# A change to a kernel

A Trainium2 kernel in raw Bass. Each change is traced through the code before it is run; then its result is given, and at the end why.

## The inputs

The reference program's inputs, by name, type and shape:

~~~text
x: float32 [8, 56, 256]
ctx_1024: float32 [8, 1500, 128]
mask_BxS2_bf1: bool [8, 1500]
L0_xattn_Wq: float32 [256, 2048]
L0_xattn_Wk: float32 [128, 2048]
L0_xattn_Wv: float32 [128, 2048]
L0_xattn_Wo: float32 [2048, 256]
L0_xattn_gq: float32 [128]
L0_xattn_gk: float32 [128]
L0_ffn_w_fc: float32 [1024, 256]
L0_ffn_w_proj: float32 [256, 1024]
L1_xattn_Wq: float32 [256, 2048]
L1_xattn_Wk: float32 [128, 1024]
L1_xattn_Wv: float32 [128, 1024]
L1_xattn_Wo: float32 [2048, 256]
L1_ffn_gate_w: float32 [8, 256]
L1_ffn_w_gate: float32 [8, 256, 176]
L1_ffn_w_up: float32 [8, 256, 176]
L1_ffn_w_down: float32 [8, 176, 256]
L1_ffn_sw_gate: float32 [256, 352]
L1_ffn_sw_up: float32 [256, 352]
L1_ffn_sw_down: float32 [352, 256]
~~~

## The kernel

This version passes the check below. Parts that the changes do not touch are left out, as marked.

~~~python
# ... lines 1 to 3 stand in the diff
ALU = mybir.AluOpType
ACT = mybir.ActivationFunctionType
AX = mybir.AxisListType
F32 = mybir.dt.float32
F16 = mybir.dt.float16
U8 = mybir.dt.uint8
B, SQ, DM = 8, 56, 256
SK, CD = 1500, 128
# ... lines 12 to 18 stand in the diff
HU = 8
QU = HU * SQ
QJ = QU // TP
NU = B * H // HU
SW = KT * QU
# ... lines 24 to 26 left out
IT = 88
# ... lines 28 to 33 stand in the diff
        return
    eng.wait_ge(sem, value)
def build(nc, x, ctx, mask, Wq0, Wk0, Wv0, Wo0, gq, gk, w_fc, w_proj,
          Wq1, Wk1, Wv1, Wo1, gate_w, w_gate, w_up, w_down, sw_gate, sw_up, sw_down, out):
    with ExitStack() as st:
        def sb(name, shape, dt=F32):
            return st.enter_context(nc.sbuf_tensor(name, shape, dt))
        def ps(name, shape, dt=F32):
# ... lines 42 to 73 stand in the diff
        mv = sb("mv", [TP, NT, 2])
        lnv = sb("lnv", [TP, NT])
        lnr = sb("lnr", [TP, NT])
# ... lines 77 to 80 left out
        wsum = sb("wsum", [128, 2])
        gam = sb("gam", [128, 2])
        thr = sb("thr", [128, 2, 2])
        amx = sb("amx", [TP, NT])
# ... lines 85 to 90 stand in the diff
            return (0, 2)[u % 2] if l == 0 else u % 3
        wq_sb = S0[:, 0:KK * H * HD].rearrange("p (k n) -> p k n", k=KK)
        qn = S0[0:TP, 4096:5120]
# ... lines 94 to 108 left out
        wfc_sb = wbuf[:, 0:2048].rearrange("p (o d) -> p o d", o=FO)
        wpj_sb = wbuf[:, 2048:4096].rearrange("p (o d) -> p o d", o=KK)
        t_fc = wbuf[:, 4096:5120].bitcast(F16).rearrange("p (o d) -> p o d", o=FO)
# ... lines 112 to 118 stand in the diff
        zT = S1[:, 3584:3584 + 896].bitcast(F16).rearrange("p (l k t) -> p l k t", l=2, k=KK)
        hbuf = qk_flat.bitcast(F32)[0:TP, 0:NT * FF] \
# ... lines 121 to 134 left out
        rsm = moe[0:TP, 8532:8536]
# ... lines 136 to 142 stand in the diff
        pk = ps("pk", [128, 2, 1024])
        praw = ps("praw", [128, 2, 512])
        pA = ps("pA", [128, 512])
        pB = ps("pB", [128, 512])
# ... lines 147 to 152 stand in the diff
        ld_ctx = [sem(f"ld_ctx{b}") for b in range(B)]
# ... lines 154 to 156 left out
        idz, consts, chain, pchain = sem("idz"), sem("consts"), sem("chain"), sem("pchain")
# ... lines 158 to 163 stand in the diff
                                                                sem("qn_ready"), sem("qT_ps"), sem("qT_ready"))
        qk_ps, qk_hi, qk_lo = sem("qk_ps"), sem("qk_hi"), sem("qk_lo")
        k_ps, k_sq, k_red, k_var, k_rstd = sem("k_ps"), sem("k_sq"), sem("k_red"), sem("k_var"), sem("k_rstd")
        k_ln, k_r0, k_newton = sem("k_ln"), sem("k_r0"), sem("k_newton")
        mask_ready, mbias_ready, ctx_masked = sem("mask_ready"), sem("mbias_ready"), sem("ctx_masked")
        class Attn:
            def __init__(self, l):
                self.raw = sem(f"raw{l}")
                self.score = sem(f"score{l}")
                self.mstep = sem(f"mstep{l}")
                self.maccT = sem(f"maccT{l}")
                self.mcol = sem(f"mcol{l}")
                self.mbc = sem(f"mbc{l}")
# ... lines 177 to 186 stand in the diff
                self.y = sem(f"y{l}")
                self.x = sem(f"x{l}")
        at = [Attn(0), Attn(1)]
        wabs, wsum_ps, gam_ready, tern, ternT_ps, ternT = (sem("wabs"), sem("wsum_ps"), sem("gam_ready"),
# ... lines 191 to 194 left out
        gwT_ps, gwT_ready, lg_ps, lg_sub, lg_exp, comb_ready = (sem("gwT_ps"), sem("gwT_ready"), sem("lg_ps"),
# ... lines 196 to 202 stand in the diff
            xv = x.rearrange("b s d -> (b s) d").rearrange("(j p) d -> p j d", p=TP)
# ... lines 204 to 235 stand in the diff
                sp.dma_start(wg_sb[:, e], w_gate[e].rearrange("(k p) i -> p k i", p=128)).then_inc(ld_moe, 16)
                sp.dma_start(wu_sb[:, e], w_up[e].rearrange("(k p) i -> p k i", p=128)).then_inc(ld_moe, 16)
# ... lines 238 to 244 stand in the diff
            wait(sp, ye_used, NT * (E + 1))
            sp.dma_start(ov, x_sb[:, :, :]).then_inc(stored, 16)
            sp.wait_ge(stored, 16)
        @block.gpsimd
        def _(pool):
            pool.memset(ident[:, :], 0.0).then_inc(idz, 1)
            pool.memset(ident16[:, :], 0.0).then_inc(idz, 1)
            pool.wait_ge(idz, 2)
            for m in (ident, ident16):
# ... lines 254 to 261 stand in the diff
            ln_pow(0)
# ... lines 263 to 298 stand in the diff
            pool.affine_select(out=tri, in_=tri, compare_op=ALU.is_gt, fill=0.0, base=0,
                               pattern=[[1, E], [-1, E]], channel_multiplier=0).then_inc(tri_ready, 1)
            ln_pow(5)
        @block.tensor
        def _(pe):
            def transpose(out_, in_, idn):
                k = in_.shape[0]
                return pe.transpose(out_, in_, idn[0:k, 0:k])
            def stream_T(n, ready, count):
                wait(pe, ready, count)
                for k in range(KK):
# ... lines 310 to 316 stand in the diff
                for i in range(4):
                    h = 4 * q + i
                    mm = transpose(bank[q % 2][:, i * 128:(i + 1) * 128], wk_sb[:, h * 128:(h + 1) * 128], ident)
                mm.then_inc(wkT_ps, 1)
            def context_T(b):
                pe.wait_ge(ld_ctx[b], 16)
                for q in range(3):
# ... lines 324 to 330 stand in the diff
                for i in range(HU):
# ... lines 332 to 369 left out
            def keys(b, g, before=None):
                u = 2 * b + g
                for t in range(KT):
                    if before:
                        before(t)
                    wait(pe, k_sq, u * KT + t - 1)
                    for n in range(2):
                        o = pk[0:KP, t % 2, n * 512:(n + 1) * 512]
                        c0 = g * 1024 + n * 512
                        for i, (lc, lw) in enumerate(((0, 0), (0, 1), (1, 0))):
                            mm = pe.matmul(o, ctxT[:, lc, b, t, :], wk16[:, lw, c0:c0 + 512],
                                           start=(i == 0), stop=(i == 2))
                    mm.then_inc(k_ps, 1)
# ... lines 383 to 392 left out
            def max_T(l, u):
                a = at[l]
                pe.wait_ge(a.mstep, (KT - 1) * (u + 1))
                for j in range(QJ):
                    mm = transpose(pA[0:TP, j * KP:(j + 1) * KP], macc[:, j * TP:(j + 1) * TP], ident)
                mm.then_inc(a.maccT, 1)
            def max_spread(l, u):
# ... lines 400 to 468 stand in the diff
                pe.wait_ge(ld_wvo[l], 32)
                for h in range(H + 1):
# ... lines 471 to 477 left out
                    if h > 0:
# ... lines 479 to 485 left out
                        if h == H:
# ... lines 487 to 494 stand in the diff
            for q in range(8):
# ... lines 496 to 553 left out
                fold(1, g)
            pe.wait_ge(qk_lo, 2 * H)
# ... lines 556 to 587 stand in the diff
                mm = transpose(pA[:, k * E:(k + 1) * E], gw_sb[:, k * 128:(k + 1) * 128], ident)
            mm.then_inc(gwT_ps, 1)
            pe.wait_ge(at[1].x, NT)
# ... lines 591 to 622 left out
        def _(act):
# ... lines 624 to 636 left out
            def fold_hi(l, g):
                for i in range(HU):
                    n = l * H + g * HU + i
                    act.wait_ge(qk_ps, n + 1)
                    act.activation(qk[:, :, g, 0, i * SQ:(i + 1) * SQ],
                                   fold_bank(l, n).rearrange("p (b q) -> p b q", b=B),
                                   ACT.Copy).then_inc(qk_hi, 1)
            for g in range(2):
                for j in range(NT):
                    i = g * NT + j
                    act.wait_ge(q_ps, i + 1)
# ... lines 648 to 653 stand in the diff
                        if g == 1 and j == 0 and n == 0:
                            act.wait_ge(qk_ps, HU)
                        pt = pA if n == 0 else pB
                        act.activation(qT[0][:, 4 * n:4 * n + 4, j * TP:(j + 1) * TP],
                                       pt[:, 0:4 * TP].rearrange("p (h t) -> p h t", h=4),
                                       ACT.Copy).then_inc(qT_ready, 1)
                if g == 0:
                    fold_hi(0, 0)
            def square(u, t):
# ... lines 663 to 680 stand in the diff
                act.wait_ge(k_ln, u + 1)
                act.activation(krstd[:, :, :], ktmp[:, :, :], ACT.Exp, scale=-0.5).then_inc(k_r0, 1)
            act.wait_ge(wkT_ps, 4)
            act.wait_ge(wk_lo, 1)
# ... lines 685 to 702 stand in the diff
                step0(0, g, g)
            with act.Fori(1, B - 1) as b:
                for g in range(2):
                    step0(b, g, None)
# ... lines 707 to 716 stand in the diff
                    act.wait_ge(a.oT_ps, h + 1)
                    act.activation(oT[l][:, h % 2, :], praw[:, h % 2, 0:TOK], ACT.Copy).then_inc(a.oT, 1)
# ... lines 719 to 738 left out
            for g in range(2):
                for i in range(HU):
# ... lines 741 to 744 left out
                    act.activation(qT[1][:, i, :], bank[m % 2][:, 0:TOK], ACT.Copy).then_inc(qT_ready, 1)
                fold_hi(1, g)
            def step1(b, g, mb, slot, n):
# ... lines 748 to 775 stand in the diff
                act.activation(xnT[:, k, :], bank[2 + k][:, 0:TOK], ACT.Copy).then_inc(xnT_ready, 1)
            act.wait_ge(lg_sub, 1)
            act.activation(ex, lg, ACT.Exp).then_inc(lg_exp, 1)
# ... lines 779 to 783 left out
        def _(dve):
# ... lines 785 to 832 left out
            for g in range(2):
                for j in range(NT):
# ... lines 835 to 841 left out
                    dve.tensor_tensor(qn.rearrange("p (h d) -> p h d", h=HU),
                                      pk[0:TP, i % 2, :].rearrange("p (h d) -> p h d", h=HU),
                                      qrstd[:, :].unsqueeze(2).broadcast_to([TP, HU, HD]),
                                      ALU.mult).then_inc(qn_ready, 1)
                if g == 0:
                    fold_lo(0, 0)
# ... lines 848 to 854 stand in the diff
                dve.tensor_reduce(ssq[:, t, :], sq[0:KP, t % 2, :].rearrange("p (h d) -> p h d", h=HU),
                                  AX.X, ALU.add).then_inc(k_red, 1)
            def key_var(u):
                dve.wait_ge(k_red, KT * (u + 1))
                dve.tensor_scalar(ssq[:, :, :], ssq[:, :, :], 1.0 / 256.0, HD * 1e-5, ALU.mult,
                                  ALU.add).then_inc(k_var, 1)
# ... lines 861 to 870 left out
            def max_col(l, u):
                a = at[l]
                dve.wait_ge(a.maccT, u + 1)
                dve.tensor_reduce(mcol[:, :], pA[0:TP, 0:QJ * KP].rearrange("p (j s) -> p j s", j=QJ), AX.X,
                                  ALU.max).then_inc(a.mcol, 1)
            def subtract(l, u, slot, c):
# ... lines 877 to 898 stand in the diff
                dve.scalar_tensor_tensor(out=t, in0=r0, scalar=-0.5, in1=r0, op0=ALU.mult,
                                         op1=ALU.mult).then_inc(k_newton, 1)
                dve.wait_ge(k_newton, 2 * u + 1)
                dve.tensor_tensor(t, t, v, ALU.mult).then_inc(k_newton, 1)
# ... lines 903 to 910 left out
            def step0(b, g, n):
                a, u = at[0], 2 * b + g
                s = tiles(slot_of(0, g)).rearrange("p t (h q) -> p t h q", h=HU)
                dve.wait_ge(k_rstd, u + 1)
# ... lines 915 to 927 stand in the diff
# ... lines 928 to 932 left out
                for t in range(m, KT):
# ... lines 934 to 942 stand in the diff
            with dve.Fori(1, B - 1) as b:
                for g in range(2):
# ... lines 945 to 952 stand in the diff
                    dve.tensor_tensor(x_sb[:, j, :], bank[j][0:TP, 0:DM], x_sb[:, j, :],
                                      ALU.add).then_inc(at[l].x, 1)
                dve.wait_ge(at[l].x, NT)
            dve.wait_ge(wsum_ps, 1)
# ... lines 957 to 1022 left out
            for q in range(2):
                dve.wait_ge(wkT_ps, 5 + q)
                dve.tensor_copy(wkT[1][:, 4 * q:4 * q + 4, :],
                                (pA if q == 0 else pB)[:, :].rearrange("p (h c) -> p h c", h=4)).then_inc(wkT_ready, 1)
            normalise(4, x_sb, xn, 1e-5, xn_ready)
            for g in range(2):
# ... lines 1029 to 1054 stand in the diff
            dve.tensor_copy(gwT, pA[:, 0:KK * E].rearrange("p (k e) -> p k e", k=KK)).then_inc(gwT_ready, 1)
# ... lines 1056 to 1058 left out
            dve.tensor_tensor(lg, pl, rmx.unsqueeze(2).broadcast_to([TP, NT, E]), ALU.subtract).then_inc(lg_sub, 1)
# ... lines 1060 to 1111 left out
~~~

## The check

Each version is built for the chip and then run in the instruction-level simulator with its race detector on. The run must end, and the outputs must be finite and agree with the reference within bounds. A version can fail by a data race, a semaphore race, a deadlock, NaN or inf, wrong values, a read of memory that it has not written, or a refusal by the build. The simulator fills memory that was never written with NaN and refuses most reads of bytes that still belong to an earlier tile.

## Change 1, to the kernel above

~~~diff
--- before.py
+++ after.py
@@ -1,3 +1,4 @@
+import math
 from contextlib import ExitStack
 import concourse.bass as bass
 from concourse import mybir
@@ -12,7 +13,6 @@
 H, HD = 16, 128
 KV1 = 8
 KP, KT = 125, 12
-CW = CD + 1
 NT, TP = 4, 112
 TOK = NT * TP
 KK = DM // 128
@@ -28,6 +28,10 @@
 NHT = E * EI // IT
 NST = 2 * EI // IT
 EXPG = 3
+NC = KT // EXPG
+CH = EXPG * QU
+NSC = 2
+SHIFT = 11 * math.log(2.0)
 NEG = -1.0e30
 def wait(eng, sem, value):
     if isinstance(value, int) and value <= 0:
@@ -42,32 +46,38 @@
             return st.enter_context(nc.psum_tensor(name, shape, dt))
         def sem(name):
             return st.enter_context(nc.semaphore(name))
-        ctx_flat = sb("ctx_sb", [128, B * KT * CW])[:, :]
-        ctx_sb = ctx_flat.rearrange("p (b t c) -> p b t c", b=B, t=KT)
+        ctx_flat = sb("ctx16", [128, B * 2 * KT * CD], F16)[:, :]
+        ctx16 = ctx_flat.rearrange("p (b l t c) -> p b l t c", b=B, l=2, t=KT)
         ctxT_flat = sb("ctxT", [128, 2 * B * KT * KP], F16)[:, :]
         ctxT = ctxT_flat.rearrange("p (l b t n) -> p l b t n", l=2, b=B, t=KT)
         S_flat = sb("S", [128, 2 * SW])[:, :]
         S = S_flat.rearrange("p (r n) -> p r n", r=2)
         qk_flat = sb("qk", [128, B * 2 * 2 * QU], F16)[:, :]
-        qk = qk_flat.rearrange("p (b g l n) -> p b g l n", b=B, g=2, l=2)
-        acT = qk_flat.bitcast(F32).rearrange("p (b g n) -> p b g n", b=B, g=2)
+        qk = qk_flat.rearrange("p (g b l n) -> p b g l n", b=B, g=2, l=2)
+        acT = qk_flat.bitcast(F32).rearrange("p (g b n) -> p b g n", b=B, g=2)
+        stage = qk_flat.bitcast(F32)[:, B * QU:B * QU + 2 * KT * CD].rearrange("p (r t c) -> p r t c", r=2, t=KT)
         wbuf = sb("wbuf", [128, 6144])
         x_sb = sb("x_sb", [TP, NT, DM])
-        xn = sb("xn", [TP, NT, DM])
+        xn_flat = sb("xn", [128, NT * DM])[:, :]
+        xn = xn_flat[0:TP].rearrange("p (j d) -> p j d", j=NT)
         xnT = sb("xnT", [128, KK, TOK])
         ident = sb("ident", [128, 128])
         ident16 = sb("ident16", [128, 128], F16)
+        ones = sb("ones", [128, 128])
+        ones16 = sb("ones16", [128, 128], F16)
         macc = sb("macc", [KP, QU])
         msp = sb("msp", [KP, QU])
         mcol = sb("mcol", [TP, QJ])
-        acn = xn[:, 0:2, :].rearrange("p j d -> p (j d)").rearrange("p (j c) -> p j c", c=CD)
-        rden = sb("rden", [TP, QJ])
-        ssq = sb("ssq", [KP, KT, HU])
-        krstd = sb("krstd", [KP, KT, HU])
-        ktmp = sb("ktmp", [KP, KT, HU])
+        dacc = xn_flat[0:KP, 0:QU]
+        rden = xn_flat[:, QU:2 * QU]
+        ssq, krstd, ktmp = [t.rearrange("p (t h) -> p t h", t=KT) for t in (
+            xnT[0:KP, :, :].rearrange("p k n -> p (k n)")[:, CH // 2:CH // 2 + KT * HU],
+            xnT[0:KP, :, :].rearrange("p k n -> p (k n)")[:, CH // 2 + KT * HU:CH // 2 + 2 * KT * HU],
+            wbuf[0:KP, SW + CH // 2:SW + CH // 2 + KT * HU])]
         mask_u8 = sb("mask_u8", [KP, B, KT], U8)
         mask_f = sb("mask_f", [KP, B, KT])
-        half_bias = sb("half_bias", [KP, B, KT])
+        half_bias = sb("half_bias", [KP, B + 3, KT])
+        shift = sb("shift", [128, 1])
         mbias = sb("mbias", [KP, 3, KT])
         mhalf = sb("mhalf", [128, 1])
         stats = sb("stats", [TP, NT, 2, 6])
@@ -85,6 +95,13 @@
         namx = sb("namx", [TP, NT])
         S0, S1 = S[:, 0, :], S[:, 1, :]
         slots = [S0, S1, wbuf[:, 0:SW]]
+        p_hi = [wbuf[0:KP, SW:SW + CH // 2].bitcast(F16).rearrange("p (t n) -> p t n", t=EXPG),
+                xnT[0:KP, :, :].rearrange("p k n -> p (k n)")[:, 0:CH // 2].bitcast(F16)
+                .rearrange("p (t n) -> p t n", t=EXPG)]
+        def chunk(slot, c):
+            return slots[slot][0:KP, c * CH:(c + 1) * CH].rearrange("p (t n) -> p t n", t=EXPG)
+        def p_lo(slot, c):
+            return slots[slot][0:KP, c * CH:c * CH + CH // 2].bitcast(F16).rearrange("p (t n) -> p t n", t=EXPG)
         def tiles(slot):
             return slots[slot][0:KP].rearrange("p (t n) -> p t n", t=KT)
         def slot_of(l, u):
@@ -112,7 +129,6 @@
         t_pj = wbuf[:, 5120:6144].bitcast(F16).rearrange("p (o d) -> p o d", o=KK)
         tneg = S0[:, 2944:3968].bitcast(F16)
         wabs_out = S0[:, 3968:4992].bitcast(F16)
-        ones = S0[:, 4992:5120]
         fcT = wbuf[:, 0:1024].bitcast(F16).rearrange("p (k n) -> p k n", k=KK)
         pjT = wbuf[:, 1024:2048].bitcast(F16).rearrange("p (o n) -> p o n", o=FO)
         hT16 = S1[:, 0:3584].bitcast(F16).rearrange("p (l o t) -> p l o t", l=2, o=FO)
@@ -136,7 +152,7 @@
         gt = moe[0:TP, 8600:8856].rearrange("p (j a b) -> p j a b", j=NT, a=E)
         eq = moe[0:TP, 8856:9112].rearrange("p (j a b) -> p j a b", j=NT, a=E)
         tri = moe[0:TP, 9112:9176].rearrange("p (a b) -> p a b", a=E)
-        wd_sb = ctx_flat[0:IT, 0:(NHT + NST) * DM] \
+        wd_sb = ctx_flat.bitcast(F32)[0:IT, 0:(NHT + NST) * DM] \
             .rearrange("p (n d) -> p n d", d=DM)
         hT = S_flat[0:IT, 0:(NHT + NST) * TOK] \
             .rearrange("p (n t) -> p n t", t=TOK)
@@ -147,6 +163,9 @@
         pA16 = pA[:, :].bitcast(F16)
         pB16 = pB[:, :].bitcast(F16)
         bank = [pk[:, 0, 0:512], pk[:, 0, 512:1024], pk[:, 1, 0:512], pk[:, 1, 512:1024]]
+        PV0, DEN0 = pB[:, 0:QU], pA[:, 0:QU]
+        def banks1(g):
+            return bank[g][:, 0:QU], bank[2 + g][:, 0:QU]
         def fold_bank(l, n):
             return (praw[:, n % 2, :] if l == 0 or n % 4 < 2 else (pA, pB)[n % 2][:, :])[:, 0:TOK]
         ld_x, ld_g, ld_wk, ld_wq, ld_mask = sem("ld_x"), sem("ld_g"), sem("ld_wk"), sem("ld_wq"), sem("ld_mask")
@@ -158,6 +177,7 @@
         ln_var, ln_rstd, xn_ready, xnT_ps, xnT_ready = (sem("ln_var"), sem("ln_rstd"), sem("xn_ready"),
                                                         sem("xnT_ps"), sem("xnT_ready"))
         ctxT_ps, ctxT_hi, ctxT_lo = sem("ctxT_ps"), sem("ctxT_hi"), sem("ctxT_lo")
+        ctx_hi, ctx_lo = sem("ctx_hi"), sem("ctx_lo")
         wk_hi, wk_lo, wkT_ps, wkT_ready, g_ready = (sem("wk_hi"), sem("wk_lo"), sem("wkT_ps"),
                                                     sem("wkT_ready"), sem("g_ready"))
         q_ps, q_sq, q_var, q_rstd, qn_ready, qT_ps, qT_ready = (sem("q_ps"), sem("q_sq"), sem("q_var"), sem("q_rstd"),
@@ -177,10 +197,11 @@
                 self.msp = sem(f"msp{l}")
                 self.sub = sem(f"sub{l}")
                 self.exp = sem(f"exp{l}")
+                self.hi = sem(f"hi{l}")
+                self.dsum = sem(f"dsum{l}")
+                self.lo = sem(f"lo{l}")
                 self.pv = sem(f"pv{l}")
                 self.rden = sem(f"rden{l}")
-                self.acn = sem(f"acn{l}")
-                self.acTps = sem(f"acTps{l}")
                 self.ac = sem(f"ac{l}")
                 self.oT_ps = sem(f"oT_ps{l}")
                 self.oT = sem(f"oT{l}")
@@ -196,7 +217,7 @@
             sem("lg_sub"), sem("lg_exp"), sem("comb_ready"))
         gu_ps, silu, moeh, ye_ps, ye_used, tri_ready = (sem("gu_ps"), sem("silu"), sem("moeh"), sem("ye_ps"),
                                                        sem("ye_used"), sem("tri_ready"))
-        ones_ready, stored = sem("ones_ready"), sem("stored")
+        stored = sem("stored")
         block = st.enter_context(nc.Block())
         @block.sync
         def _(sp):
@@ -204,32 +225,35 @@
             cv = ctx.rearrange("b (p t) c -> p b t c", t=KT)
             sp.dma_start(x_sb[:, :, :], xv).then_inc(ld_x, 16)
             sp.dma_start(wk_sb, Wk0).then_inc(ld_wk, 16)
-            sp.dma_start(ctx_sb[0:KP, 0, :, 0:CD], cv[:, 0]).then_inc(ld_ctx[0], 16)
+            sp.dma_start(stage[0:KP, 0], cv[:, 0]).then_inc(ld_ctx[0], 16)
             sp.dma_start(wq_sb, Wq0.rearrange("(k p) n -> p k n", p=128)).then_inc(ld_wq, 16)
             sp.dma_start(g2[:, 0:1], gq.rearrange("(d a) -> d a", a=1)).then_inc(ld_g, 16)
             sp.dma_start(g2[:, 1:2], gk.rearrange("(d a) -> d a", a=1)).then_inc(ld_g, 16)
-            for b in range(1, B):
-                sp.dma_start(ctx_sb[0:KP, b, :, 0:CD], cv[:, b]).then_inc(ld_ctx[b], 16)
+            sp.dma_start(stage[0:KP, 1], cv[:, 1]).then_inc(ld_ctx[1], 16)
             sp.dma_start(mask_u8[:, :, :], mask.rearrange("b (p t) -> p b t", t=KT)).then_inc(ld_mask, 16)
+            for b in range(2, B):
+                wait(sp, ctxT_ps, 3 * (b - 1))
+                wait(sp, ctx_lo, b - 1)
+                sp.dma_start(stage[0:KP, b % 2], cv[:, b]).then_inc(ld_ctx[b], 16)
             wait(sp, k_ps, NU * KT)
             wait(sp, k_red, NU * KT)
             sp.dma_start(wv_sb, Wv0.rearrange("c (h d) -> c h d", h=H)).then_inc(ld_wvo[0], 16)
             wo0_v = Wo0.rearrange("(h d) n -> d h n", h=H)
             sp.dma_start(wo_lo, wo0_v[:, 0:HU, :]).then_inc(ld_wvo[0], 16)
-            wait(sp, at[0].pv, 2 * (NU - 1))
+            wait(sp, at[0].pv, NC * (NU - 1))
             sp.dma_start(wo_hi[0], wo0_v[:, HU:H, :]).then_inc(ld_wo_hi[0], 16)
-            wait(sp, at[0].pv, 2 * NU)
+            wait(sp, at[0].pv, NC * NU)
             sp.dma_start(wfc_sb, w_fc.rearrange("(o p) d -> p o d", p=128)).then_inc(ld_ffn, 16)
             sp.dma_start(wpj_sb, w_proj.rearrange("(o p) d -> p o d", p=128)).then_inc(ld_ffn, 16)
             wait(sp, at[0].y, 1)
             wait(sp, tern, 2)
             sp.dma_start(wk1_sb, Wk1).then_inc(ld_wk1, 16)
             sp.dma_start(wq_sb, Wq1.rearrange("(k p) n -> p k n", p=128)).then_inc(ld_wq1, 16)
-            wait(sp, at[1].pv, 2 * (NU - 2))
+            wait(sp, at[1].pv, NC * (NU - 2))
             sp.dma_start(wv_sb[:, 0:KV1, :], Wv1.rearrange("c (h d) -> c h d", h=KV1)).then_inc(ld_wvo[1], 16)
             wo1_v = Wo1.rearrange("(h d) n -> d h n", h=H)
             sp.dma_start(wo_lo, wo1_v[:, 0:HU, :]).then_inc(ld_wvo[1], 16)
-            wait(sp, at[1].pv, 2 * (NU - 1))
+            wait(sp, at[1].pv, NC * (NU - 1))
             sp.dma_start(wo_hi[1], wo1_v[:, HU:H, :]).then_inc(ld_wo_hi[1], 16)
             wait(sp, at[1].raw, NU * KT)
             for e in range(E):
@@ -238,7 +262,7 @@
             sp.dma_start(sg_sb, sw_gate.rearrange("(k p) i -> p k i", p=128)).then_inc(ld_moe, 16)
             sp.dma_start(su_sb, sw_up.rearrange("(k p) i -> p k i", p=128)).then_inc(ld_moe, 16)
             sp.dma_start(gw_sb, gate_w).then_inc(ld_moe, 16)
-            wait(sp, at[1].pv, 2 * NU)
+            wait(sp, at[1].pv, NC * NU)
             sp.dma_start(wd_sb[:, 0:NHT, :], w_down.rearrange("e (a p) d -> p (e a) d", p=IT)).then_inc(ld_wd, 16)
             sp.dma_start(wd_sb[:, NHT:NHT + NST, :], sw_down.rearrange("(a p) d -> p a d", p=IT)).then_inc(ld_wd, 16)
             ov = out.rearrange("b s d -> (b s) d").rearrange("(j p) d -> p j d", p=TP)
@@ -254,8 +278,11 @@
                 pool.affine_select(out=m[:, :], in_=m[:, :], compare_op=ALU.not_equal, fill=1.0, base=0,
                                    pattern=[[-1, 128]], channel_multiplier=1).then_inc(consts, 1)
             pool.memset(mhalf[:, :], -0.5).then_inc(consts, 1)
-            pool.memset(ctx_sb[0:KP, :, :, CD:CW], 1.0).then_inc(consts, 1)
-            pool.wait_ge(consts, 4)
+            pool.memset(ones[:, :], 1.0).then_inc(consts, 1)
+            pool.memset(ones16[:, :], 1.0).then_inc(consts, 1)
+            pool.memset(shift[:, :], SHIFT).then_inc(consts, 1)
+            pool.memset(half_bias[:, B:B + 3, :], 0.0).then_inc(consts, 1)
+            pool.wait_ge(consts, 7)
             def ln_pow(n):
                 pool.wait_ge(ln_var, n + 1)
                 pool.tensor_tensor(lnr[:, :], lnv[:, :], mhalf[0:TP, :].broadcast_to([TP, NT]), ALU.pow).then_inc(ln_rstd, 1)
@@ -263,36 +290,79 @@
             for i in range(2 * NT):
                 pool.wait_ge(q_var, i + 1)
                 pool.tensor_tensor(qrstd[:, :], qvar[:, :], mhalf[0:TP, :].broadcast_to([TP, HU]), ALU.pow).then_inc(q_rstd, 1)
-            def subtract0(u, slot):
-                a = at[0]
-                pool.wait_ge(a.msp, u + 1)
-                for c in range(KT // EXPG):
-                    s = tiles(slot)[:, c * EXPG:(c + 1) * EXPG, :]
-                    pool.tensor_tensor(s, s, msp[:, :].unsqueeze(1).broadcast_to([KP, EXPG, QU]),
-                                       ALU.subtract).then_inc(a.sub, 1)
-            def batch1(b, mb, first):
-                if not first:
-                    pool.wait_ge(at[1].score, 2 * KT * (b - 2) + 1)
+                pool.wait_ge(ctx_hi, i + 1)
+                pool.tensor_tensor(ctx16[0:KP, i, 1], stage[0:KP, i % 2], ctx16[0:KP, i, 0],
+                                   ALU.subtract).then_inc(ctx_lo, 1)
+            def subtract0(u, slot, c):
+                pool.tensor_tensor(chunk(slot, c), chunk(slot, c),
+                                   msp[:, :].unsqueeze(1).broadcast_to([KP, EXPG, QU]),
+                                   ALU.subtract).then_inc(at[0].sub, 1)
+            def sum_weights(l, u, slot, c, first):
+                a, s = at[l], chunk(slot, c)
+                pool.wait_ge(a.exp, NC * u + c + 1)
+                steps = (NSC * EXPG - 1) * u
+                for t in range(EXPG):
+                    i = c * EXPG + t
+                    if i == 0:
+                        continue
+                    if i == 1:
+                        if not first:
+                            pool.wait_ge(a.pv, NC * u - (0 if l == 0 else NC - 1 - NSC))
+                    else:
+                        pool.wait_ge(a.dsum, steps + i - 1)
+                    pool.tensor_tensor(dacc, s[:, 0, :] if i == 1 else dacc, s[:, t, :], ALU.add).then_inc(a.dsum, 1)
+            def low_halves(l, u, slot, c):
+                a = at[l]
+                pool.wait_ge(a.hi, NC * u + c + 1)
+                if c < NSC:
+                    pool.wait_ge(a.dsum, (NSC * EXPG - 1) * u + c * EXPG + EXPG - 1)
+                pool.tensor_tensor(p_lo(slot, c), chunk(slot, c), p_hi[c % 2], ALU.subtract).then_inc(a.lo, 1)
+            def unit0(u, slot, first):
+                pool.wait_ge(at[0].msp, u + 1)
+                subtract0(u, slot, 0)
+                for c in range(NC):
+                    if c + 1 < NC:
+                        subtract0(u, slot, c + 1)
+                    if c < NSC:
+                        sum_weights(0, u, slot, c, first)
+                    low_halves(0, u, slot, c)
+            for g in range(2):
+                unit0(g, slot_of(0, g), g == 0)
+            with pool.Fori(1, B) as b:
+                for g in range(2):
+                    unit0(2 * b + g, slot_of(0, g), False)
+            pool.wait_ge(at[0].pv, NC * NU)
+            pool.wait_ge(mask_ready, 2)
+            def mask_context(b):
+                for l in range(2):
+                    pool.tensor_tensor(ctx16[0:KP, b, l], ctx16[0:KP, b, l],
+                                       mask_f[:, b, :].unsqueeze(2).broadcast_to([KP, KT, CD]),
+                                       ALU.mult).then_inc(ctx_masked, 1)
+            with pool.Fori(0, 5) as b:
+                mask_context(b)
+            for n in range(1, 5):
+                ln_pow(n)
+            with pool.Fori(5, B) as b:
+                mask_context(b)
+            def mask_bias(b, mb):
                 pool.tensor_tensor(mbias[:, mb, :], half_bias[:, b, :], half_bias[:, b, :],
                                    ALU.add).then_inc(mbias_ready, 1)
-                pool.tensor_tensor(ctx_sb[0:KP, b, :, :], ctx_sb[0:KP, b, :, :],
-                                   mask_f[:, b, :].unsqueeze(2).broadcast_to([KP, KT, CW]),
-                                   ALU.mult).then_inc(ctx_masked, 1)
-            for g in range(2):
-                subtract0(g, slot_of(0, g))
-            with pool.Fori(1, B) as b:
-                for g in range(2):
-                    subtract0(2 * b + g, slot_of(0, g))
-            wait(pool, at[0].pv, 2 * (NU - 1))
-            pool.memset(ones, 1.0).then_inc(ones_ready, 1)
-            for n in range(1, 5):
-                ln_pow(n)
-            pool.wait_ge(mask_ready, 2)
-            for b in range(2):
-                batch1(b, b, True)
+            def unit1(b, g, mb, slot, first=False):
+                u = 2 * b + g
+                for c in range(NC):
+                    if c < NSC:
+                        sum_weights(1, u, slot, c, first)
+                    low_halves(1, u, slot, c)
+                if g == 1:
+                    pool.wait_ge(at[1].score, KT * (u + 1))
+                    mask_bias(b + 3, mb)
+            for b in range(3):
+                mask_bias(b, b)
+            for u in range(4):
+                unit1(u // 2, u % 2, u // 2, slot_of(1, u), u == 0)
             with pool.Fori(0, 2) as i:
-                for k in range(3):
-                    batch1(3 * i + 2 + k, (2 + k) % 3, False)
+                for k in range(6):
+                    unit1(3 * i + 2 + k // 2, k % 2, (2 + k // 2) % 3, slot_of(1, 4 + k))
             pool.wait_ge(at[1].raw, NU * KT)
             pool.memset(tri, 1.0).then_inc(pchain, 1)
             pool.wait_ge(pchain, 1)
@@ -310,7 +380,7 @@
                     for j in range(NT):
                         mm = transpose(bank[2 + k][:, j * TP:(j + 1) * TP], xn[:, j, k * 128:(k + 1) * 128], ident)
                     mm.then_inc(xnT_ps, 1)
-            pe.wait_ge(consts, 4)
+            pe.wait_ge(consts, 7)
             pe.wait_ge(ld_wk, 16)
             for q in range(4):
                 wait(pe, wkT_ready, q - 1)
@@ -324,7 +394,7 @@
                     n = 3 * b + q
                     wait(pe, ctxT_lo, n - 1)
                     for i in range(4):
-                        mm = transpose(praw[:, n % 2, i * KP:(i + 1) * KP], ctx_sb[0:KP, b, 4 * q + i, 0:CD], ident)
+                        mm = transpose(praw[:, n % 2, i * KP:(i + 1) * KP], stage[0:KP, b % 2, 4 * q + i, :], ident)
                     mm.then_inc(ctxT_ps, 1)
             stream_T(0, xn_ready, NT)
             def fold(l, g):
@@ -400,69 +470,84 @@
                 a = at[l]
                 pe.wait_ge(a.mcol, u + 1)
                 for j in range(QJ):
-                    mm = pe.transpose(pA[0:KP, j * TP:(j + 1) * TP], mcol[:, j:j + 1].broadcast_to([TP, KP]),
+                    mm = pe.transpose((pA, pB)[l][0:KP, j * TP:(j + 1) * TP], mcol[:, j:j + 1].broadcast_to([TP, KP]),
                                       ident[0:TP, 0:TP])
                 mm.then_inc(a.mbc, 1)
-            def attend(l, b, g, slot, outs, between=None):
+            def weights(l, slot, c, den, stop):
+                for t in range(EXPG):
+                    pe.matmul(den, ones16[0:KP, :], p_hi[c % 2][:, t, :], start=False, stop=False)
+                    mm = pe.matmul(den, ones16[0:KP, :], p_lo(slot, c)[:, t, :], start=False,
+                                   stop=stop and t == EXPG - 1)
+                return mm
+            def attend(l, b, g, slot, c, pv, den, last=False):
                 a, u = at[l], 2 * b + g
-                s = tiles(slot)
-                for c in range(2):
-                    if l == 0 and c == 0:
-                        wait(pe, a.msp, u + 1)
-                    if l == 0 and c == 1:
-                        wait(pe, a.ac, u)
-                    if l == 1:
-                        wait(pe, a.acn, 2 * u + c - 1)
-                    for j in range(2):
-                        for t in range(KT):
-                            if c == 0 and j == 0 and t % EXPG == 0:
-                                pe.wait_ge(a.exp, u * (KT // EXPG) + t // EXPG + 1)
-                            q = 2 * c + j
-                            mm = pe.matmul(outs[c][0:TP, j * CW:(j + 1) * CW], s[:, t, q * TP:(q + 1) * TP],
-                                           ctx_sb[0:KP, b, t, :], start=(t == 0), stop=(t == KT - 1))
-                    mm.then_inc(a.pv, 1)
-                    if c == 0 and between:
-                        between()
-            def attended_T(l, u):
-                a = at[l]
-                pe.wait_ge(a.acn, 2 * u + 2)
-                wait(pe, a.ac, u)
-                for j in range(QJ):
-                    mm = transpose(pB[:, j * TP:(j + 1) * TP], acn[:, j, :], ident)
-                mm.then_inc(a.acTps, 1)
+                if c == 0:
+                    wait(pe, a.ac, u - l)
+                pe.wait_ge(a.hi, NC * u + c + 1)
+                for t in range(EXPG):
+                    for lc in range(2):
+                        pe.matmul(pv, ctx16[0:KP, b, lc, EXPG * c + t, :], p_hi[c % 2][:, t, :],
+                                  start=(c == 0 and t == 0 and lc == 0), stop=False)
+                pe.wait_ge(a.lo, NC * u + c + 1)
+                for t in range(EXPG):
+                    mm = pe.matmul(pv, ctx16[0:KP, b, 0, EXPG * c + t, :], p_lo(slot, c)[:, t, :],
+                                   start=False, stop=(c == NC - 1 and t == EXPG - 1))
+                if c == (NC - 1 if l == 0 else NSC):
+                    if l == 0:
+                        wait(pe, a.msp, (NU if last else u + 2))
+                    pe.wait_ge(a.dsum, (NSC * EXPG - 1) * (u + 1))
+                    pe.matmul(den, ones[0:KP, :], dacc, start=True, stop=False)
+                if l == 1 and c >= NSC:
+                    mm = weights(l, slot, c, den, c == NC - 1)
+                if l == 0 and c == NC - 1:
+                    for d in range(NSC, NC):
+                        mm = weights(l, slot, d, den, d == NC - 1)
+                mm.then_inc(a.pv, 1)
             pe.wait_ge(wk_lo, 1)
             pe.wait_ge(qn_ready, 2 * NT)
             keys(0, 0)
             pe.wait_ge(qT_ready, 4 * NT)
             fold(0, 1)
             pe.wait_ge(qk_lo, H)
+            pe.wait_ge(ctx_lo, B)
             def step0(b, g, n):
                 u = 2 * b + g
+                bp, gp = (b, 0) if g == 1 else (b - 1, 1)
                 def in_scores(t):
                     if t == 3 and n != 0:
                         max_spread(0, u - 1)
-                    if t == 8 and n not in (0, 1):
-                        attended_T(0, u - 2)
+                    if t == 7 and n not in (0, 1):
+                        attend(0, b - 1, g, slot_of(0, g), NC - 1, PV0, DEN0)
+                def in_keys(t):
+                    if t in (4, 9) and n != 0:
+                        attend(0, bp, gp, slot_of(0, gp), t // 5, PV0, DEN0)
                 scores(0, b, g, in_scores)
                 if n != -1:
                     bn, gn = (b, 1) if g == 0 else (b + 1, 0)
-                    keys(bn, gn)
+                    keys(bn, gn, in_keys)
+                else:
+                    in_keys(4)
+                    in_keys(9)
                 if n != 0:
-                    bp, gp = (b, 0) if g == 1 else (b - 1, 1)
-                    attend(0, bp, gp, slot_of(0, gp), (pA, pB))
-                    pe.wait_ge(at[0].acn, 2 * u - 1)
+                    attend(0, bp, gp, slot_of(0, gp), 2, PV0, DEN0)
+                    if n != 1:
+                        pe.wait_ge(at[0].rden, u - 1)
                 max_T(0, u)
             for g in range(2):
                 step0(0, g, g)
             with pe.Fori(1, B - 1) as b:
+                nc.disable_value_cache = True
                 for g in range(2):
                     step0(b, g, None)
+                nc.disable_value_cache = False
             step0(B - 1, 0, None)
             step0(B - 1, 1, -1)
             max_spread(0, NU - 1)
-            attended_T(0, NU - 2)
-            attend(0, B - 1, 1, slot_of(0, 1), (pA, pB))
-            attended_T(0, NU - 1)
+            attend(0, B - 1, 0, slot_of(0, 0), NC - 1, PV0, DEN0)
+            for c in range(NC):
+                if c == NC - 1:
+                    pe.wait_ge(at[0].rden, NU - 1)
+                attend(0, B - 1, 1, slot_of(0, 1), c, PV0, DEN0, last=True)
             def project(l):
                 a = at[l]
                 pe.wait_ge(a.ac, NU)
@@ -487,8 +572,7 @@
                             mm.then_inc(a.y, 1)
                     if l == 0 and h == HU:
                         pe.wait_ge(wabs, 2)
-                        pe.wait_ge(ones_ready, 1)
-                        pe.matmul(pA[:, 0:2], ones, wsum[:, :], start=True, stop=True).then_inc(wsum_ps, 1)
+                        pe.matmul(pA[:, 0:2], ones[:, :], wsum[:, :], start=True, stop=True).then_inc(wsum_ps, 1)
             project(0)
             pe.wait_ge(gam_ready, 1)
             pe.wait_ge(tern, 2)
@@ -556,32 +640,32 @@
             def step1(b, g, slot, n):
                 u = 2 * b + g
                 def in_scores(t):
-                    if t == 3 and n >= 1:
+                    if t == 2 and n >= 1:
+                        max_T(1, u - 1)
+                    if t == 5 and n >= 1:
+                        if n >= 2:
+                            pe.wait_ge(at[1].sub, NC * (u - 1))
                         max_spread(1, u - 1)
-                    if t == 8 and n >= 3:
-                        attended_T(1, u - 3)
+                    if t > 0 and t % EXPG == 0 and n >= 2:
+                        attend(1, b - 1, g, (slot + 1) % 3, t // EXPG - 1, *banks1(g))
                 scores(1, b, g, in_scores)
-                def between():
-                    if n >= 1:
-                        pe.wait_ge(at[1].sub, 4 * u)
-                    max_T(1, u)
                 if n >= 2:
-                    pe.wait_ge(ctx_masked, b)
-                    attend(1, b - 1, g, (slot + 1) % 3, (bank[0], bank[1]), between)
-                else:
-                    between()
+                    attend(1, b - 1, g, (slot + 1) % 3, NC - 1, *banks1(g))
             for u in range(4):
                 step1(u // 2, u % 2, slot_of(1, u), u)
             with pe.Fori(0, 2) as i:
+                nc.disable_value_cache = True
                 for k in range(6):
                     step1(3 * i + 2 + k // 2, k % 2, slot_of(1, 4 + k), 9)
-            max_spread(1, NU - 1)
-            attended_T(1, NU - 3)
-            pe.wait_ge(ctx_masked, B)
-            attend(1, B - 1, 0, slot_of(1, NU - 2), (bank[0], bank[1]))
-            attended_T(1, NU - 2)
-            attend(1, B - 1, 1, slot_of(1, NU - 1), (bank[0], bank[1]))
-            attended_T(1, NU - 1)
+                nc.disable_value_cache = False
+            max_T(1, NU - 1)
+            for c in range(NC):
+                attend(1, B - 1, 0, slot_of(1, NU - 2), c, *banks1(0))
+                if c == 0:
+                    pe.wait_ge(at[1].sub, NC * (NU - 1))
+                    max_spread(1, NU - 1)
+            for c in range(NC):
+                attend(1, B - 1, 1, slot_of(1, NU - 1), c, *banks1(1))
             project(1)
             pe.wait_ge(ld_moe, 16 * (2 * E + 3))
             for k in range(KK):
@@ -648,6 +732,7 @@
                     wait(act, q_var, i)
                     act.activation(qsq, pk[0:TP, i % 2, :], ACT.Square).then_inc(q_sq, 1)
                     context_hi(i)
+                    act.activation(ctx16[0:KP, i, 0], stage[0:KP, i % 2], ACT.Copy).then_inc(ctx_hi, 1)
                     for n in range(2):
                         m = 2 * i + n
                         act.wait_ge(qT_ps, m + 1)
@@ -663,18 +748,17 @@
                 act.wait_ge(k_ps, u * KT + t + 1)
                 wait(act, k_red, u * KT + t - 1)
                 act.activation(sq[0:KP, t % 2, :], pk[0:KP, t % 2, :], ACT.Square).then_inc(k_sq, 1)
-            def exps(l, u, slot, c):
+            def exps(l, u, slot, c, first=False):
                 a = at[l]
-                act.wait_ge(a.sub, u * (KT // EXPG) + c + 1)
-                s = slots[slot][0:KP, c * EXPG * QU:(c + 1) * EXPG * QU]
-                act.activation(s, s, ACT.Exp).then_inc(a.exp, 1)
+                act.wait_ge(a.sub, u * NC + c + 1)
+                act.activation(chunk(slot, c), chunk(slot, c), ACT.Exp, bias=shift[0:KP, :]).then_inc(a.exp, 1)
+                if not first or c > 1:
+                    act.wait_ge(a.pv, NC * u + (max(0, c - 1) if l == 0 else c - 1))
+                act.wait_ge(a.exp, u * NC + c + 1)
+                act.activation(p_hi[c % 2], chunk(slot, c), ACT.Copy).then_inc(a.hi, 1)
             def copy_max(u):
                 act.wait_ge(at[0].mbc, u + 1)
                 act.activation(msp[:, :], pA[0:KP, 0:QU], ACT.Copy).then_inc(at[0].msp, 1)
-            def store_ac(l, b, g):
-                a, u = at[l], 2 * b + g
-                act.wait_ge(a.acTps, u + 1)
-                act.activation(acT[:, b, g, :], pB[:, 0:QU], ACT.Copy).then_inc(a.ac, 1)
             def key_r0(u):
                 act.wait_ge(k_var, u + 1)
                 act.activation(ktmp[:, :, :], ssq[:, :, :], ACT.Ln).then_inc(k_ln, 1)
@@ -685,18 +769,21 @@
             for t in range(KT):
                 square(0, t)
             key_r0(0)
+            act.wait_ge(ctx_lo, B)
             fold_hi(0, 1)
             def step0(b, g, n):
                 u = 2 * b + g
+                def exps0(c):
+                    if n != 0:
+                        exps(0, u - 1, slot_of(0, 1 - g), c, n == 1)
                 if n != 0:
                     copy_max(u - 1)
-                if n not in (0, 1):
-                    store_ac(0, b - 1, g)
+                exps0(0)
                 for t in range(KT):
                     if n != -1:
                         square(u + 1, t)
-                    if n != 0 and t % 3 == 2:
-                        exps(0, u - 1, slot_of(0, 1 - g), t // 3)
+                    if t in (1, 6, 10):
+                        exps0((1, 6, 10).index(t) + 1)
                 if n != -1:
                     key_r0(u + 1)
             for g in range(2):
@@ -707,10 +794,8 @@
             step0(B - 1, 0, None)
             step0(B - 1, 1, -1)
             copy_max(NU - 1)
-            store_ac(0, B - 1, 0)
-            for c in range(KT // EXPG):
+            for c in range(NC):
                 exps(0, NU - 1, slot_of(0, 1), c)
-            store_ac(0, B - 1, 1)
             def project(l):
                 a = at[l]
                 for h in range(H):
@@ -748,28 +833,27 @@
                 a, u = at[1], 2 * b + g
                 if g == 0:
                     act.wait_ge(mbias_ready, b + 1)
-                if n >= 3:
-                    act.wait_ge(a.pv, 2 * (u - 2))
                 for t in range(KT):
+                    if n >= 3 and t % EXPG == 0:
+                        act.wait_ge(a.pv, NC * (u - 3) + t // EXPG + 1)
                     act.wait_ge(a.raw, u * KT + t + 1)
                     act.activation(tiles(slot)[:, t, :], praw[0:KP, t % 2, 0:QU], ACT.Identity,
                                    bias=mbias[:, mb, t:t + 1], scale=float(HD) ** -0.5).then_inc(a.score, 1)
-                if n >= 3:
-                    bp, gp = (b - 1, 0) if g == 1 else (b - 2, 1)
-                    store_ac(1, bp, gp)
-                if n >= 1:
-                    for c in range(KT // EXPG):
-                        exps(1, u - 1, (slot + 2) % 3, c)
+                    if t % EXPG == EXPG - 1:
+                        c = t // EXPG
+                        if c < NC - 1 and n >= 2:
+                            exps(1, u - 2, (slot + 1) % 3, c + 1, n == 2)
+                        if c == NC - 1 and n >= 1:
+                            exps(1, u - 1, (slot + 2) % 3, 0, n == 1)
             for u in range(4):
                 step1(u // 2, u % 2, u // 2, slot_of(1, u), u)
             with act.Fori(0, 2) as i:
                 for k in range(6):
                     step1(3 * i + 2 + k // 2, k % 2, (2 + k // 2) % 3, slot_of(1, 4 + k), 9)
-            store_ac(1, B - 2, 1)
-            for c in range(KT // EXPG):
+            for c in range(1, NC):
+                exps(1, NU - 2, slot_of(1, NU - 2), c)
+            for c in range(NC):
                 exps(1, NU - 1, slot_of(1, NU - 1), c)
-            store_ac(1, B - 1, 0)
-            store_ac(1, B - 1, 1)
             project(1)
             for k in range(KK):
                 act.wait_ge(xnT_ps, 3 * KK + k + 1)
@@ -848,7 +932,7 @@
             dve.wait_ge(ld_mask, 16)
             dve.tensor_copy(mask_f[:, :, :], mask_u8[:, :, :]).then_inc(mask_ready, 1)
             dve.wait_ge(mask_ready, 1)
-            dve.tensor_scalar(half_bias[:, :, :], mask_f[:, :, :], -NEG / 2, NEG / 2, ALU.mult,
+            dve.tensor_scalar(half_bias[:, 0:B, :], mask_f[:, :, :], -NEG / 2, NEG / 2, ALU.mult,
                               ALU.add).then_inc(mask_ready, 1)
             def key_sum(u, t):
                 dve.wait_ge(k_sq, u * KT + t + 1)
@@ -877,22 +961,17 @@
                 a = at[l]
                 if c == 0:
                     dve.wait_ge(a.mbc, u + 1)
-                s = tiles(slot)[:, c * EXPG:(c + 1) * EXPG, :]
-                dve.tensor_tensor(s, s, pA[0:KP, 0:QU].unsqueeze(1).broadcast_to([KP, EXPG, QU]),
+                s = chunk(slot, c)
+                dve.tensor_tensor(s, s, pB[0:KP, 0:QU].unsqueeze(1).broadcast_to([KP, EXPG, QU]),
                                   ALU.subtract).then_inc(a.sub, 1)
-            def finish(l, u, outs, c):
-                a = at[l]
-                dve.wait_ge(a.pv, 2 * u + c + 1)
-                v = outs[c][0:TP, 0:2 * CW].rearrange("p (j c) -> p j c", j=2)
-                if c == 0:
-                    wait(dve, a.acTps, u)
-                r = rden[:, 2 * c:2 * c + 2]
-                dve.tensor_scalar(r, v[:, :, CD], 1e-30, None, ALU.max).then_inc(a.rden, 1)
-                dve.wait_ge(a.rden, 4 * u + 2 * c + 1)
-                dve.reciprocal(r, r).then_inc(a.rden, 1)
-                dve.wait_ge(a.rden, 4 * u + 2 * c + 2)
-                dve.tensor_tensor(acn[:, 2 * c:2 * c + 2, :], v[:, :, 0:CD],
-                                  r.unsqueeze(2).broadcast_to([TP, 2, CD]), ALU.mult).then_inc(a.acn, 1)
+            def finish(l, b, g, pv, den):
+                a, u = at[l], 2 * b + g
+                dve.wait_ge(a.pv, NC * (u + 1))
+                if isinstance(u, int):
+                    wait(dve, a.ac, u)
+                dve.reciprocal(rden, den).then_inc(a.rden, 1)
+                dve.wait_ge(a.rden, u + 1)
+                dve.tensor_tensor(acT[:, b, g, :], pv, rden, ALU.mult).then_inc(a.ac, 1)
             def key_newton(u):
                 r0, t, v = krstd[:, :, :], ktmp[:, :, :], ssq[:, :, :]
                 dve.wait_ge(k_r0, u + 1)
@@ -915,13 +994,15 @@
                 if n == 0:
                     dve.wait_ge(qT_ps, 4 * NT)
                     dve.wait_ge(qk_ps, H)
-                if n not in (0, 1):
-                    dve.wait_ge(a.pv, 2 * (u - 1))
                 for t in range(KT):
+                    if n not in (0, 1) and t % EXPG == 0 and t // EXPG < NC - 1:
+                        dve.wait_ge(a.pv, NC * (u - 2) + (t // EXPG + 1 if t // EXPG < NSC else NC))
                     dve.wait_ge(a.raw, u * KT + t + 1)
                     dve.tensor_tensor(s[:, t, :, :], praw[0:KP, t % 2, 0:QU].rearrange("p (h q) -> p h q", h=HU),
                                       krstd[:, t, :].unsqueeze(2).broadcast_to([KP, HU, SQ]),
                                       ALU.mult).then_inc(a.score, 1)
+                if n not in (0, 1):
+                    finish(0, b - 1, g, PV0, DEN0)
                 m = 1
                 if n != -1:
                     for t in range(KT):
@@ -934,9 +1015,6 @@
                     max_step(0, u, slot_of(0, g), t)
                 if n != -1:
                     key_newton(u + 1)
-                if n != 0:
-                    finish(0, u - 1, (pA, pB), 0)
-                    finish(0, u - 1, (pA, pB), 1)
                 max_col(0, u)
             for g in range(2):
                 step0(0, g, g)
@@ -945,8 +1023,8 @@
                     step0(b, g, None)
             step0(B - 1, 0, None)
             step0(B - 1, 1, -1)
-            for c in range(2):
-                finish(0, NU - 1, (pA, pB), c)
+            for g in range(2):
+                finish(0, B - 1, g, PV0, DEN0)
             def residual(l):
                 dve.wait_ge(at[l].y, 1)
                 for j in range(NT):
@@ -1029,26 +1107,29 @@
                 fold_lo(1, g)
             def step1(b, g, slot, n):
                 u = 2 * b + g
-                subs = list(range(KT // EXPG)) if n >= 1 else []
+                if n >= 2:
+                    subtract(1, u - 2, (slot + 1) % 3, NC - 1)
+                if n >= 1:
+                    max_col(1, u - 1)
                 for t in range(1, KT):
                     max_step(1, u, slot, t)
-                    if t >= 4 and t % 2 == 0 and subs:
-                        subtract(1, u - 1, (slot + 2) % 3, subs.pop(0))
-                if n >= 2:
-                    finish(1, u - 2, (bank[0], bank[1]), 0)
-                max_col(1, u)
-                if n >= 2:
-                    finish(1, u - 2, (bank[0], bank[1]), 1)
+                    if t == 2 and n >= 3:
+                        bf, gf = (b - 1, 0) if g == 1 else (b - 2, 1)
+                        finish(1, bf, gf, *banks1(gf))
+                    if t in (4, 7, 10) and n >= 1:
+                        subtract(1, u - 1, (slot + 2) % 3, t // EXPG - 1)
             for u in range(4):
                 step1(u // 2, u % 2, slot_of(1, u), u)
             with dve.Fori(0, 2) as i:
                 for k in range(6):
                     step1(3 * i + 2 + k // 2, k % 2, slot_of(1, 4 + k), 9)
-            for c in range(KT // EXPG):
+            subtract(1, NU - 2, slot_of(1, NU - 2), NC - 1)
+            max_col(1, NU - 1)
+            finish(1, B - 2, 1, *banks1(1))
+            for c in range(NC):
                 subtract(1, NU - 1, slot_of(1, NU - 1), c)
-            for u in (NU - 2, NU - 1):
-                for c in range(2):
-                    finish(1, u, (bank[0], bank[1]), c)
+            for g in range(2):
+                finish(1, B - 1, g, *banks1(g))
             residual(1)
             normalise(5, x_sb, xn, 1e-5, xn_ready)
             dve.wait_ge(gwT_ps, 1)
~~~

### Trace

1. Hunks, in order.
- Constants: `CW` goes; `NC`=4, `CH`=1344, `NSC`=2 and `SHIFT` come.
- Buffers: `ctx16` (F16 high/low), `stage` inside `qk`, `ones`, `ones16`, `dacc` and `rden` in `xn_flat`, `ssq`/`krstd` in the tail of `xnT`, `ktmp` in the tail of `wbuf`, `half_bias` with B+3 rows, `shift`, and `p_hi`/`p_lo`.
- PSUM: layer 0 uses `pB` for values and `pA` for denominators. Layer 1 uses `bank[g]` and `bank[2+g]`.
- Semaphores: `ctx_hi`, `ctx_lo`, `hi`, `dsum`, `lo` are new; `acn`, `acTps`, `ones_ready` go. `pv` now counts 4 per unit.
- SP: context is staged in two buffers.
- Pool: context low parts, `unit0`, masking, `unit1`.
- PE: `weights`, `attend` by chunk. ACT: `exps` also makes the high half. DVE: `finish` is two operations on [128,448].

2. Extents. QU=448, SW=5376. `stage` covers floats 3584 to 6656 of 7168, all in the g=1 half. `p_hi[0]` is `wbuf` 5376..6048 and `ktmp` 6048..6144, exactly the end. `p_hi[1]` is `xnT` 0..672, then `ssq` to 768 and `krstd` to 864, of 896. `dacc` and `rden` use 896 of 1024. Context memory falls by 384 bytes per partition, the key statistics by 1152; `ones` and `ones16` add 768, `half_bias` 144. SBUF use falls overall.

3. Could a stage refill overtake a reader? For b=2, SP waits `ctxT_ps`≥3 (all three groups of transposes of b=0) and `ctx_lo`≥1, which follows `ctx_hi`. For b=7 it waits 18 and 6, completing b=5. Closed. The g=1 half of `qk` is written by `fold_hi(0, 1)` after ACT waits `ctx_lo`≥8. PE waits the same count before `step0`.

4. Constants. PE waits `consts`≥7: two selects, `mhalf`, `ones`, `ones16`, `shift`, `half_bias` make seven. ACT's read of `shift` follows `a.sub`, which in layer 0 comes from Pool after its own wait for 7. DVE writes rows 0..7 of `half_bias`, Pool rows 8..10, and the last `mask_bias(b + 3, mb)` reads row 10.

5. Partial sum counts. Additions for i=1..5 give 5 `dsum` per unit. i=2 waits steps+1, i=3 steps+2. `low_halves` waits 2 for c=0 and 5 for c=1, so the fp32 weights are summed before `p_lo` overwrites them. Chunks 2 and 3 enter through `weights`. All twelve key tiles enter the denominator once. Is `dacc` overwritten before PE reads it? Layer 0 waits `pv`≥4u; layer 1 waits 4u-1, the third chunk of unit u-1, where its `dacc` matmul stands. Closed.

6. Layer 0, middle step u=4. DVE tile 0 waits `pv`≥9, tile 3 waits 10, tile 6 waits 12. The twelfth increment is `attend` c=3 of unit 2, placed by PE at t=7. Does t=6 in DVE deadlock against it? PE at t=7 needs at most the score of tile 5, with two `praw` halves, and tile 5 waits only `pv`≥10. That attend also needs `msp`≥4, and ACT does `copy_max(3)` first in its step. It can run, so tile 6 proceeds.

7. Same step, keys. ACT makes `hi` of unit 3 c=0 after `pv`≥12. PE at key tile 4 attends c=0 after `ac`≥3, from DVE's finish of unit 2, which stands before the key sums. ACT c=1 follows square 1; c=2 follows square 6 and needs `pv`≥13, given at key tile 4; c=3 follows square 10 and needs 14, given at key tile 9. No cycle.

8. `pA` in layer 0 carries transposed maxima, spread maxima and the denominator. The denominator starts after `wait(pe, a.msp, u + 2)`, so ACT has read the spread. `max_T(0, 4)` waits `rden`≥3, so DVE has read unit 2's denominator. At u=1 the missing `rden` wait is harmless: attend c=2 waits `lo`, which follows `msp`≥1. In the tail, attend of unit 14 c=3 waits `msp`≥16, given by `copy_max(NU - 1)`; unit 15 c=3 waits `rden`≥15. Closed.

9. Layer 1, u=4. ACT tile 0 waits `pv`≥5, tile 9 waits 8; unit 1 finished at the end of PE step 3. After tile 2 ACT makes unit 2 c=1, after tile 5 c=2 (needs `pv`≥9, PE t=3), after tile 8 c=3 (needs 10, PE t=6), after tile 11 unit 3 c=0 (needs 11, PE t=9). DVE supplies the last subtract of unit 2 at the start of step 4. No cycle. At n=2, `first` skips c=1's wait and c=2 waits `pv`≥1, given at PE t=3.

10. Layer 1 PSUM. `max_spread(1, 3)` writes `pB` after `sub`≥12, so unit 2's reads are over. `max_T` writes `pA` after an earlier `mcol` wait. Attend of unit 2 waits `ac`≥1, so unit 0 has left `bank[0]` and `bank[2]`. Each bank holds one open group, so no `start` clears another's bits; the Trainium skill's PSUM page makes that the condition.

11. The wait on `ctx_masked` is gone. Who orders PE's reads of masked `ctx16`? PE waits `hi`, which descends through `score` from ACT's `mbias_ready` wait. Pool issues `mask_bias` after every `mask_context`. The Trainium skill's GPSIMD page says one Pool instruction does not hold back the next, but each core takes them in turn and completion needs all eight. Completion of `mask_bias` therefore follows completion of the masking. This is sound on the chip; it remains exposed only if the detector ignores completion order in one engine.

12. `rden` reuse in layer 1. With a loop value, `if isinstance(u, int)` drops the `ac` wait. In step u, DVE's reciprocal for unit u-3 overwrites what the multiply of u-4 read, and `pv`≥4(u-2) proves only `ac`≥u-4, one short. Both are VectorE operations, with other operations and waits between. The Trainium skill's VectorE page gives a strict FIFO in which a next operation waits for the pipe to empty; its warning concerns a later read of a fresh write, and the reciprocal-to-multiply read has `a.rden` ≥ u+1. Here the earlier read and the later write stay in order: before that `finish`, DVE waits `mstep`, raised by an operation of its own that stands after the read. Layer 0 is covered outright by PE's `ac`≥u.

13. Values. `exp` times 2^11 peaks at 2048, inside fp16; the shift cancels in the quotient. Only low×low is dropped. A masked key has weight zero and zero context. `acT` for (b,g) overwrites `qk` of the same unit, whose scores are done. `ac` ends at 16 per layer, matching `pe.wait_ge(a.ac, NU)`.

14. `ktmp` at `wbuf` 6048 is written by `key_r0(0)` while `fold(0, 1)` may still read `wkT[0]`; the lines placing `wkT` are left out, so nothing is charged.

15. No certain fault was found. The riskiest new access is PE's read of masked `ctx16` without `ctx_masked`, closed by the `mbias_ready` wait behind the score chain; the `rden` overwrite in the layer 1 loop is next. If it fails, a reported race is the likeliest form. The forecast is a pass.

Verdict before the run: it passes the check (chance of passing: 74 in 100).

### Result

The version passed the check.

## Why change 1 passed

A near version failed with a data race:

~~~text
RaceCondition: Single-core race (core 0)
WRITE(qk) without proper synchronization with prior op READ(qk) which is Pool instruction #31, but this WRITE is only synchronized with Pool instructions through #30.
Prior Instruction I-172 :  PL TensorTensor wait:S[ctx_hi]>=8 out=[dt.float16@ctx16_set+23040:[[24576, 125], [1, 1536]]] in=[dt.float32@qk_set+5120:[[7168, 125], [1, 1536]], dt.float16@ctx16_set+21504:[[24576, 125], [1, 1536]]] op=AluOpType.subtract  update:S[ctx_lo]++1
[cut]
~~~

From that version to this one:

~~~diff
--- before.py
+++ after.py
@@ -537,6 +537,8 @@
                 step0(0, g, g)
             with pe.Fori(1, B - 1) as b:
+                nc.disable_value_cache = True
                 for g in range(2):
                     step0(b, g, None)
+                nc.disable_value_cache = False
             step0(B - 1, 0, None)
             step0(B - 1, 1, -1)
@@ -638,5 +640,4 @@
             def step1(b, g, slot, n):
                 u = 2 * b + g
-                ba = b - 1 if n < 9 else pe.snap(b - 1, min_val=0, max_val=B - 1)
                 def in_scores(t):
                     if t == 2 and n >= 1:
@@ -647,13 +648,15 @@
                         max_spread(1, u - 1)
                     if t > 0 and t % EXPG == 0 and n >= 2:
-                        attend(1, ba, g, (slot + 1) % 3, t // EXPG - 1, *banks1(g))
+                        attend(1, b - 1, g, (slot + 1) % 3, t // EXPG - 1, *banks1(g))
                 scores(1, b, g, in_scores)
                 if n >= 2:
-                    attend(1, ba, g, (slot + 1) % 3, NC - 1, *banks1(g))
+                    attend(1, b - 1, g, (slot + 1) % 3, NC - 1, *banks1(g))
             for u in range(4):
                 step1(u // 2, u % 2, slot_of(1, u), u)
             with pe.Fori(0, 2) as i:
+                nc.disable_value_cache = True
                 for k in range(6):
                     step1(3 * i + 2 + k // 2, k % 2, slot_of(1, 4 + k), 9)
+                nc.disable_value_cache = False
             max_T(1, NU - 1)
             for c in range(NC):
@@ -767,4 +770,5 @@
                 square(0, t)
             key_r0(0)
+            act.wait_ge(ctx_lo, B)
             fold_hi(0, 1)
             def step0(b, g, n):
@@ -964,4 +968,6 @@
                 a, u = at[l], 2 * b + g
                 dve.wait_ge(a.pv, NC * (u + 1))
+                if isinstance(u, int):
+                    wait(dve, a.ac, u)
                 dve.reciprocal(rden, den).then_inc(a.rden, 1)
                 dve.wait_ge(a.rden, u + 1)
~~~

The tightest place is the reuse of `stage`. It is an F32 view of floats 3584 to 6656 of `qk`, the g=1 half. Pool's last context subtraction, i=7, reads `stage[0:KP, 1]` from float 5120. `fold_hi(0, 1)` on ACT writes the high halves of that same g=1 region.

ACT's other wait there is `qk_ps`. It descends through PE from the query work, and so likely from Pool's last `q_rstd` power, which is issued just before the last subtraction. The lines of DVE that would join them are left out.

The near version lacked `act.wait_ge(ctx_lo, B)` before `fold_hi(0, 1)`. Its message names exactly this read: `ctx_hi` >= 8, input `qk_set+5120`, increment of `ctx_lo`, Pool instruction #31, while the write is ordered only through #30. The writer is cut from the message; likely it is `fold_hi(0, 1)`. PE's own `pe.wait_ge(ctx_lo, B)` stands after `fold(0, 1)`, so it could not cover this write.

With the wait, ACT starts the overwrite only after all eight subtractions. The rule is from the code and the message: for a read by a compute instruction, a count raised by the reader itself, by a later compute instruction of its engine, or at or behind a later drain of that engine, must be awaited, directly or through a chain of waits, before another engine reuses its bytes.

The trace in hindsight. The forecast was right. Step 3 decided it: the g=1 half is written "after ACT waits `ctx_lo`≥8", the very wait the near version lacked. It passed over this in one line, and step 15 ranked other accesses as riskier.

Step 12 is false in "a next operation waits for the pipe to empty": the Trainium skill's VectorE page adds that an operation that is not held starts earlier. Nor does that page state the strict FIFO that the step credits to it; the skill's TensorE and PSUM pages do. Its count, `ac` one short, recounts correctly.

The pass settles, for the checker, the doubts of step 11 on `ctx_masked` and step 12 on `rden`; on the chip both are not run. Step 14 rested on left-out lines, and no race was reported there. The extents, `dsum`, `pv` and `rden` counts of the other steps recount correctly.

To carry over. When a staging buffer is laid over memory that another engine will later write, check that each writer waits, directly or through a chain, for each engine whose compute instructions read the staged bytes, on a semaphore raised by its last reader, by a later compute instruction of that engine, or at or behind a later drain of it; a wait on an earlier instruction of the reader's queue does not cover it.
